# A change to a kernel

A Trainium2 kernel in raw Bass. Each change is traced through the code before it is run; then its result is given, and at the end why.

## The inputs

From the reference program:

~~~python
kernel_name = 'mk_xattn_ffn_d1_seqx_r8_a53ef8'
~~~

The reference program's inputs, by name, type and shape:

~~~text
x: float32 [16, 256, 128]
ctx_1024: float32 [16, 64, 128]
mask_BxS2_ik0: int32 [16, 64]
L0_xattn_Wq: float32 [128, 128]
L0_xattn_Wk: float32 [128, 128]
L0_xattn_Wv: float32 [128, 128]
L0_xattn_Wo: float32 [128, 128]
L0_ffn_gate_w: float32 [8, 128]
L0_ffn_wi_gate: float32 [8, 512, 128]
L0_ffn_wi_up: float32 [8, 512, 128]
L0_ffn_wo: float32 [8, 128, 512]
~~~

## The kernel

This version passes the check below. Parts that the changes do not touch are left out, as marked.

~~~python
from contextlib import ExitStack
import concourse.bass as bass
import numpy as np
from concourse import mybir
F32 = mybir.dt.float32
F32R = mybir.dt.float32r
BF16 = mybir.dt.bfloat16
I32 = mybir.dt.int32
ALU = mybir.AluOpType
ACT = mybir.ActivationFunctionType
AX = mybir.AxisListType
P = 128
B, LQ, LK, D = 16, 256, 64, 128
HEADS, DPH = 16, 8
GROUPS, HG = 4, 4
TOKENS = B * LQ
TILES = TOKENS // P
E, F, TOPK = 8, 512, 2
CAP = int(TOKENS / E * 1.25)
ESLOTS = TOPK * CAP
SLOTS = E * ESLOTS
STILES = ESLOTS // P
ROW = 132
EPS = 1e-5
BIG = float(2.0 ** 127)
SCALE = DPH ** -0.5
ONE_ROW = 96
NROW = ONE_ROW + 1 + HEADS
FT = F // P
CHUNKS = [(0, 4), (4, 3), (7, 3)]
KBUF = 4
VROW = 2 * 144
BLOCKS = [(0, 4), (4, 4), (8, 2), (10, 2), (12, 1), (13, 1), (14, 1), (15, 1)]
ROUTED = {first + n + 2: m for m, (first, n) in enumerate(BLOCKS)}
POINTS = [(0, 1), (2, 3), (4, 5), (6, 7), (8, 9), (10, 11), (), (), (), (12, 13), (14, 15), (16, 17, 18, 19, 20, 21)]
SENDS = {8: 3, 9: 3, 10: 2, 11: 3, 12: 3, 13: 3, 14: 3, 15: 3, 16: 3, 17: 2, 18: 2, 19: 2}
PLACED = 16 * 4 * HG
C_IDENT = 0
C_KMASK = C_IDENT + P
C_VMASK = C_KMASK + GROUPS * HG
C_REV = C_VMASK + 2 * P
C_BASE = C_REV + E
C_LIMIT = C_BASE + TOPK * E
C_TRASH = C_LIMIT + TOPK
C_TOKEN = C_TRASH + TILES * TOPK
C_TRI = C_TOKEN + TILES
NCONST = C_TRI + P
# ... lines 48 to 73 left out
def program(nc, x, ctx, mask, wq, wk, wv, wo, gate, wgu, wdn, const, empty, zeros, out):
    slots = nc.dram_tensor("slots", [SLOTS + TOPK * TOKENS, ROW], F32, kind="Internal").ap()
    x_t = x.rearrange("(t p) d -> p t d", p=P)
    out_t = out[0:TOKENS, :].rearrange("(t p) d -> p t d", p=P)
    with ExitStack() as stack:
        def sb(name, shape, dt=F32, where=stack):
            return where.enter_context(nc.sbuf_tensor(name, shape, dt))
        def sem(name):
            return stack.enter_context(nc.semaphore(name))
        X = sb("X", [P, TILES, D])
        C = sb("C", [P, NCONST])
        W_RAW = [sb(f"w_raw{v}", [P, 2 * F + FT * D]) for v in range(2)]
        W_HI = [sb(f"w_hi{v}", [P, 2 * F], F32R) for v in range(2)]
        W_LO = [sb(f"w_lo{v}", [P, 2 * F], F32R) for v in range(2)]
        XL = [sb(f"xl{v}", [P, STILES, ROW]) for v in range(2)]
        IDX = [sb(f"idx{v}", [P, STILES], I32) for v in range(2)]
        part1 = ExitStack()
        def s1(name, shape, dt=F32):
            return sb(name, shape, dt, part1)
        TRI = s1("tri", [P, P], BF16)
        ONES = s1("ones", [P, P], BF16)
        CTX = s1("ctx", [P, B, LK])
        CTXM = s1("ctxm", [P, B, LK])
        CTX_HI = s1("ctx_hi", [P, B * LK], F32R)
        CTX_LO = s1("ctx_lo", [P, B * LK], F32R)
        MASKI = s1("maski", [P, B, LK], I32)
        MASKF = s1("maskf", [P, B, LK])
        ANY = s1("any", [P, B])
        NW = D + GROUPS * 96
        WQK = s1("wqk", [P, NW])
        WQK_HI = s1("wqk_hi", [P, NW], F32R)
        WQK_LO = s1("wqk_lo", [P, NW], F32R)
        SEL_HI = s1("sel_hi", [P, GROUPS, 3, 32], F32R)
        SEL_LO = s1("sel_lo", [P, GROUPS, 3, 32], F32R)
        WV = s1("wv", [P, D])
        WO = s1("wo", [P, D])
        GATE = s1("gate", [P, E])
        KC = s1("kc", [P, B, GROUPS, LK])
        V2 = s1("v2", [P, B, VROW])
        STATS = s1("stats", [P, TILES, 6])
        MV = s1("mv", [P, TILES, 2])
        VE = s1("ve", [P, TILES])
        RSTD = s1("rstd", [P, TILES])
        HALF = s1("half", [P, TILES])
        XN = [s1(f"xn{v}", [P, 2, D]) for v in range(2)]
        XT_HI = [s1(f"xt_hi{v}", [P, LQ], F32R) for v in range(2)]
        XT_LO = [s1(f"xt_lo{v}", [P, LQ], F32R) for v in range(2)]
        Q_HI = s1("q_hi", [P, LQ], F32R)
        Q_LO = s1("q_lo", [P, LQ], F32R)
        QS = [s1(f"qs{v}", [P, GROUPS, LQ], F32R) for v in range(2)]
        KS = s1("ks", [P, KBUF, GROUPS, HG * LK], F32R)
        MNEG = [s1(f"mneg{v}", [P, 2, 1 + HEADS]) for v in range(2)]
        PROBS = [s1(f"probs{v}", [P, GROUPS, 2, LQ]) for v in range(2)]
        LOGD = s1("logd", [P, LQ])
        GUESS = s1("guess", [P, LQ])
        ERR = s1("err", [P, LQ])
        RNEG = s1("rneg", [P, LQ])
        AT = s1("at", [P, LQ])
# ... lines 132 to 135 left out
        RALL = s1("rall", [P, TILES, ROW])
        X2T = [s1(f"x2t{v}", [P, LQ]) for v in range(2)]
        LOGIT = s1("logit", [P, TILES, E])
# ... lines 139 to 141 left out
        TOP = s1("top", [P, 8, TOPK])
        CODE = s1("code", [P, 8, TOPK])
        OH = s1("oh", [P, 8, TOPK, E], BF16)
        SEEN = s1("seen", [P, TOPK * E], BF16)
        ADDED = s1("added", [P, TOPK * E])
        DELTA = s1("delta", [P, 8])
        EXPD = s1("expd", [P, 8])
        DEN = s1("den", [P, 8])
        LIMIT = s1("limit", [P, 8, TOPK])
        PAST = s1("past", [P, 8, TOPK], I32)
        TRASH = s1("trash", [P, TILES, TOPK], I32)
        SLOT = s1("slot", [P, TILES, TOPK], I32)
        part1.close()
        part2 = ExitStack()
        def s2(name, shape, dt=F32):
            return sb(name, shape, dt, part2)
        EX_HI = [s2(f"ex_hi{v}", [P, ESLOTS], F32R) for v in range(2)]
        EX_LO = [s2(f"ex_lo{v}", [P, ESLOTS], F32R) for v in range(2)]
        SG = [s2(f"sg{v}", [P, 512]) for v in range(2)]
        H = [s2(f"h{v}", [P, FT, 512]) for v in range(2)]
        YS = [s2(f"ys{v}", [P, 4, D]) for v in range(2)]
        part2.close()
        BANK = [stack.enter_context(nc.psum_tensor(f"bank{i}", [P, 512], F32)) for i in range(8)]
        MX, ST, QP, DEN_PS, M0, M1 = BANK[0:2], BANK[2:4], BANK[4], BANK[5], BANK[6], BANK[7]
        OUT_PS = ST[1]
        RANKS = DEN_PS[:, LQ:2 * LQ]
        K_PS = [MX[0], MX[1], QP, DEN_PS]
        GATE_PS, UP_PS, TB, Y_PS = BANK[0:2], BANK[2:4], BANK[4:6], BANK[6:8]
        const_in, mask_in, ctx_in, w_in = sem("const_in"), sem("mask_in"), sem("ctx_in"), sem("w_in")
        x_in = [sem(f"x_in{q}") for q in range(4)]
        ext_in, wqk_in = sem("ext_in"), sem("wqk_in")
        filled = sem("filled")
        raw_in = [sem(f"raw_in{v}") for v in range(2)]
        setup = sem("setup")
# ... lines 176 to 194 left out
        rk_used, slot_ready = sem("rk_used"), sem("slot_ready")
        sent = [sem(f"sent{v}") for v in range(2)]
        xl_in = [sem(f"xl_in{v}") for v in range(2)]
        w_hi_ready, w_ready = sem("w_hi_ready"), sem("w_ready")
        tb_full, ex_hi_ready, ex_ready, idx_ready = sem("tb_full"), sem("ex_hi_ready"), sem("ex_ready"), sem("idx_ready")
        g_full, u_full = sem("g_full"), sem("u_full")
        sg_ready, h_ready, dn_full, y_ready = sem("sg_ready"), sem("h_ready"), sem("dn_full"), sem("y_ready")
        returned = [sem(f"returned{v}") for v in range(2)]
        spare_in, stored = sem("spare_in"), sem("stored")
        IDENT = C[:, C_IDENT:C_IDENT + P]
        KMASK = C[:, C_KMASK:C_VMASK]
        VMASK = C[:, C_VMASK:C_REV].rearrange("p (s g c) -> p s g c", s=2, g=GROUPS)
        def over_batches(eng, step):
            for i in range(-1, B + 4):
                step(0, i)
        def has(it, off, ahead):
            return not isinstance(it, int) or 0 <= off + ahead < B
        def wait(eng, s, value):
            if not isinstance(value, int) or value > 0:
                eng.wait_ge(s, value)
        def held(eng, value):
            return value if isinstance(value, int) else eng.to_reg(value)
        def over_experts(eng, pair):
            pair(0, False)
            with eng.Fori(1, E // 2 - 1) as it:
                pair(it, False)
            pair(E // 2 - 1, True)
        RETURNS = [[sum(CHUNKS[m % 3][1] for m in range(n) if m % 2 == w) for w in range(2)] for n in range(7)]
        block = stack.enter_context(nc.Block())
        @block.sync
        def _(sp):
            sp.dma_start(MASKI[:].rearrange("p b k -> p (b k)"),
                         mask.rearrange("b k -> (b k)").rearrange("(a n) -> a n", a=1).to_broadcast([P, B * LK])
                         ).then_inc(mask_in, 16)
# ... lines 229 to 231 left out
            sp.dma_start(X[:, 0:8, :], x_t[:, 0:8, :]).then_inc(x_in[0], 16)
            sp.dma_start(C[:], const).then_inc(const_in, 16)
            sp.dma_start(WV[:], wv).then_inc(w_in, 16)
            for q in range(1, 4):
# ... lines 236 to 245 left out
            for v in range(2):
                sp.dma_start(W_RAW[v][:, 0:2 * F], wgu[v]).then_inc(raw_in[v], 16)
                sp.dma_start(W_RAW[v][:, 2 * F:], wdn[v]).then_inc(raw_in[v], 16)
            sp.wait_ge(k_used, 8)
            sp.wait_ge(ext_in, 64)
            def place_keys(j):
                b = slice(2 * j, 2 * j + 2)
                to = slice(2 * j % KBUF, 2 * j % KBUF + 2)
                done = keys_in[j % 2]
                sp.wait_ge(st_full, 4 * (2 * j - 2))
                for part in range(4):
                    for h in range(HG):
                        rows = slice(32 * part + DPH * h, 32 * part + DPH * h + DPH) if part < 3 else slice(ONE_ROW, ONE_ROW + 1)
                        sp.dma_start(KS[rows, to, :, h * LK:(h + 1) * LK].bitcast(F32), KC[rows, b, :, :]).then_inc(done, 16)
            def store_sums(i):
                sp.wait_ge(x1_ready, i + 1)
                sp.dma_start(out_t[:, 2 * i:2 * i + 2, :], X[:, 2 * i:2 * i + 2, :]).then_inc(stored, 16)
# ... lines 263 to 273 left out
            def pair(it, last):
                for v in range(2):
                    if last:
                        continue
                    sp.wait_ge(y_ready, 6 * it + 3 * v + 3)
                    e = 2 * it + (v + 2)
                    sp.dma_start(W_RAW[v][:, 0:2 * F], wgu[bass.ds(e, 1)].rearrange("a p f -> (a p) f")).then_inc(raw_in[v], 16)
                    sp.dma_start(W_RAW[v][:, 2 * F:], wdn[bass.ds(e, 1)].rearrange("a p f -> (a p) f")).then_inc(raw_in[v], 16)
                    sp.dma_start(XL[v][:], slots[bass.ds(e * ESLOTS, ESLOTS), :].rearrange("(t p) c -> p t c", p=P)
                                 ).then_inc(xl_in[v], 16)
# ... lines 284 to 289 left out
        def _(pool):
# ... lines 291 to 313 left out
            def inverse_deviation(part, tiles):
                pool.wait_ge(ve_ready, part)
                nc.gpsimd.tensor_tensor(RSTD[:, tiles], VE[:, tiles], HALF[:, tiles], ALU.pow).then_inc(rstd_ready, 1)
            inverse_deviation(1, slice(0, 8))
            pool.wait_ge(const_in, 16)
            pool.wait_ge(k_used, 8)
            pool.wait_ge(ext_in, 64)
            def spread_keys(i):
                nc.gpsimd.tensor_tensor(
                    KS[0:NROW, i].rearrange("p g (h k) -> p g h k", h=HG),
                    KC[0:NROW, i].unsqueeze(2).to_broadcast([NROW, GROUPS, HG, LK]),
                    KMASK[0:NROW].rearrange("p (g h) -> p g h", g=GROUPS).unsqueeze(3).to_broadcast([NROW, GROUPS, HG, LK]),
                    ALU.mult).then_inc(ks_ready, 1)
            def inverse_deviation2(it, off):
                i, u = 2 * it + off, off % 2
                wait(pool, ve2_ready, i - 1)
                nc.gpsimd.tensor_tensor(RSTD2[u][:], VE2[u][:], HALF[:, 0:2], ALU.pow).then_inc(rstd2_ready, 1)
            def send(tile):
                for k in range(TOPK):
                    nc.gpsimd.indirect_dma_start(
                        out=slots[:, :], out_offset=bass.IndirectOffsetOnAxis(ap=SLOT[:, tile, k:k + 1], axis=0),
                        in_=RALL[:, tile, :], in_offset=None).then_inc(sent[k], 16)
            def step(it, off):
                if has(it, off, -2):
# ... lines 338 to 344 left out
                for tile in range(first, first + SENDS.get(off, 0)):
                    if tile == 0:
                        pool.wait_ge(filled, 16 * E)
                    for m, (b0, n) in enumerate(BLOCKS):
                        if tile == 2 * b0:
                            pool.wait_ge(slot_ready, m + 1)
                    send(tile)
            over_batches(pool, step)
            def split_weights(e, v, loads):
                loaded, used = held(pool, 32 * loads), held(pool, 12 * e - 12)
                pool.wait_ge(const_in, 16)
                pool.wait_ge(raw_in[v], loaded)
                wait(pool, u_full, used)
                nc.gpsimd.tensor_copy(W_HI[v][:], W_RAW[v][:, 0:2 * F]).then_inc(w_hi_ready, 1)
                pool.wait_ge(w_hi_ready, e + 1)
                nc.gpsimd.tensor_tensor(W_LO[v][:], W_RAW[v][:, 0:2 * F], W_HI[v][:].bitcast(F32), ALU.subtract
                                        ).then_inc(w_ready, 1)
            def pair(it, last):
                for v in range(2):
                    if not (last and v == 1) and not (isinstance(it, int) and it == 0 and v == 0):
                        split_weights(2 * it + (v + 1), 1 - v, it + (v + 1))
                    for w in range(2):
                        wait(pool, returned[w], 160 * it + 16 * RETURNS[3 * v][w])
                    for c, (t0, nt) in enumerate(CHUNKS):
                        n = 3 * v + c
                        rows = held(pool, 6 * it + (n + 1))
                        pool.wait_ge(stored, 16 * B)
                        pool.wait_ge(y_ready, rows)
                        for t in range(nt):
                            j = t0 + t
                            nc.gpsimd.indirect_dma_start(
                                out=out[:, :],
                                out_offset=bass.IndirectOffsetOnAxis(ap=IDX[v][:, j:j + 1], axis=0),
                                in_=YS[n % 2][:, t, :], in_offset=None, compute_op=ALU.add).then_inc(returned[n % 2], 16)
            pool.wait_ge(spare_in, 16)
            over_experts(pool, pair)
        @block.scalar
        def _(act):
            nc.scalar.preload_act_table_set("natural_log_exp_and_others")
            act.wait_ge(wqk_in, 32)
            nc.scalar.copy(WQK_HI[:], WQK[:]).then_inc(wsplit, 1)
            act.wait_ge(setup, 3)
            nc.scalar.copy(CTX_HI[:], CTXM[:].rearrange("p b k -> p (b k)")).then_inc(ctx_split, 1)
            for n in range(8):
                g, half = n // 2, n % 2
                act.wait_ge(k_full, n + 1)
                nc.scalar.copy(KC[0:96, 8 * half:8 * half + 8, g, :].bitcast(F32R),
                               K_PS[n % 4][0:96, :].rearrange("p (b k) -> p b k", k=LK)).then_inc(k_hi, 1)
            def exps(it, off, c, j):
                i = 2 * it + (off + c)
                act.wait_ge(st_full, 4 * i + (j + 1))
                if j == 0:
                    wait(act, pv_full, i - 1)
                nc.scalar.activation(PROBS[(off + c) % 2][:, j].rearrange("p s q -> p (s q)"), ST[j % 2][:], ACT.Exp
                                     ).then_inc(p_ready, 1)
            def keep_values(n):
                act.wait_ge(v_full, n + 1)
                act.wait_ge(v2_clear, 1)
                for half in range(2):
                    rows = slice(LK * half, LK * half + LK)
                    to = V2[rows, 4 * n:4 * n + 4].rearrange("p b (s x) -> p b s x", s=2)[:, :, :, DPH * half:DPH * half + D]
                    ins = nc.scalar.copy(to.rearrange("p b s (g c) -> p b s g c", g=GROUPS)[:, :, :, :, 0:DPH],
                                         ST[n % 2][rows, :].rearrange("p (b g s f e) -> p b s g f e", b=4, g=GROUPS, s=2, f=2)[:, :, :, :, half, :])
                ins.then_inc(v_used, 1)
            def stack_queries(it, off, h):
                i, u = 2 * it + off, off % 2
                act.wait_ge(sel_full, 2 * i + (3 + h))
                if h == 0:
                    wait(act, st_full, 4 * i)
                nc.scalar.copy(QS[1 - u][0:96, 2 * h:2 * h + 2, :].rearrange("p g q -> p (g q)"), QP[0:96, :]).then_inc(qs_ready, 1)
            def step(it, off):
# ... lines 416 to 428 left out
                if has(it, off, 1):
                    act.wait_ge(q_full, i + 2)
                    nc.scalar.mul(Q_HI[:], M0[:, 0:LQ], SCALE).then_inc(qhi_ready, 1)
                if first:
                    keep_values(2)
                    keep_values(3)
                if has(it, off, -1):
                    act.wait_ge(den_full, i)
                    nc.scalar.activation(LOGD[:], DEN_PS[:, 0:LQ], ACT.Ln).then_inc(logd_ready, 1)
                if has(it, off, -2):
                    act.wait_ge(tx2_full, i - 1)
                    nc.scalar.copy(X2T[u][:], M1[:, 0:LQ]).then_inc(x2t_ready, 1)
                if has(it, off, -1):
                    act.wait_ge(logd_ready, i)
                    nc.scalar.activation(GUESS[:], LOGD[:], ACT.Exp, scale=-1.0).then_inc(guess_ready, 1)
                if has(it, off, 1):
                    stack_queries(it, off, 0)
                if off in ROUTED:
                    tiles = 2 * BLOCKS[ROUTED[off]][1]
                    act.wait_ge(delta_ready, ROUTED[off] + 1)
                    nc.scalar.activation(EXPD[:, 0:tiles], DELTA[:, 0:tiles], ACT.Exp).then_inc(expd_ready, 1)
                if has(it, off, 0):
                    act.wait_ge(mt_full, i + 1)
                    nc.scalar.copy(QS[u][ONE_ROW:NROW, :, :],
                                   M0[0:1 + HEADS, 0:LQ].unsqueeze(1).to_broadcast([1 + HEADS, GROUPS, LQ])).then_inc(aug_ready, 1)
                if has(it, off, 1):
                    stack_queries(it, off, 1)
                if has(it, off, 0):
                    exps(it, off, 0, 0)
                    exps(it, off, 0, 1)
                if off in (B + 1, B + 2):
                    v = off - B - 1
                    act.wait_ge(raw_in[v], 32)
                    nc.scalar.copy(W_HI[v][:], W_RAW[v][:, 0:2 * F]).then_inc(w_hi_ready, 1)
            over_batches(act, step)
            nc.scalar.preload_act_table_set("silu_and_others")
            def slots_hi(tn, v):
                for c, (t0, nt) in enumerate(CHUNKS):
                    act.wait_ge(tb_full, tn + (c + 1))
                    nc.scalar.copy(EX_HI[v][:, t0 * P:(t0 + nt) * P], TB[(3 * v + c) % 2][:, 0:nt * P]).then_inc(ex_hi_ready, 1)
            slots_hi(0, 0)
            def pair(it, last):
                for v in range(2):
                    for c, (t0, nt) in enumerate(CHUNKS):
                        for f in range(FT):
                            m = 12 * v + 4 * c + f
                            act.wait_ge(g_full, 24 * it + (m + 1))
                            wait(act, h_ready, 24 * it + (m - 1))
                            nc.scalar.activation(SG[m % 2][:, 0:nt * P], GATE_PS[m % 2][:, 0:nt * P], ACT.Silu).then_inc(sg_ready, 1)
                    if not (last and v == 1):
                        slots_hi(6 * it + (3 * v + 3), 1 - v)
            over_experts(act, pair)
        @block.tensor
        def _(pe):
            def product3(ps, hi, lo, m_hi, m_lo):
                nc.tensor.matmul(ps, hi, m_hi, start=True, stop=False)
                nc.tensor.matmul(ps, lo, m_hi, start=False, stop=False)
                return nc.tensor.matmul(ps, hi, m_lo, start=False, stop=True)
# ... lines 487 to 497 left out
            def row_scores(it, off, m):
                i, u = 2 * it + off, off % 2
                t, b = m // 2, m % 2
                if m == 0:
# ... lines 502 to 504 left out
                    else:
                        pe.wait_ge(keys_in[i // 2 % 2], PLACED * (i // 4))
                wait(pe, m_ready, 4 * i + (m - 1))
                for gg in range(2):
                    g = 2 * b + gg
                    mm = nc.tensor.matmul(MX[b][:, gg * HG * LK:(gg + 1) * HG * LK],
                                          QS[u][0:ONE_ROW + 1, g, t * P:(t + 1) * P], KS[0:ONE_ROW + 1, i % KBUF, g, :],
                                          start=True, stop=True)
                mm.then_inc(mx_full, 1)
            def scores(it, off, c, j):
                i, u = 2 * it + (off + c), (off + c) % 2
                if j == 0:
                    pe.wait_ge(aug_ready, i + 1)
                wait(pe, p_ready, 4 * i + (j - 1))
                if isinstance(it, int) and i == 0 and j < 2:
                    pe.wait_ge(v_used, 4)
                for s in range(2):
                    mm = nc.tensor.matmul(ST[j % 2][:, s * LQ:(s + 1) * LQ], KS[0:NROW, i % KBUF, j, s * P:(s + 1) * P],
                                          QS[u][0:NROW, j, :], start=True, stop=True)
                mm.then_inc(st_full, 1)
            def select(it, off, h):
                i = 2 * it + off
                if h == 0:
                    pe.wait_ge(qlo_ready, i + 2)
                wait(pe, qs_ready, 2 * i + (2 + h))
                for gg in range(2):
                    g = 2 * h + gg
                    ps = QP[0:96, gg * LQ:(gg + 1) * LQ]
                    nc.tensor.matmul(ps, SEL_HI[:, g].rearrange("p a c -> p (a c)"), Q_HI[:], start=True, stop=False)
                    mm = nc.tensor.matmul(ps, SEL_LO[:, g].rearrange("p a c -> p (a c)"), Q_LO[:], start=False, stop=True)
                mm.then_inc(sel_full, 1)
            def project_values(n):
                pe.wait_ge(w_in, 48)
                if n >= 2:
                    pe.wait_ge(v_used, n - 1)
                for b in range(4):
                    for copy in range(2):
                        mm = nc.tensor.matmul(ST[n % 2][copy * LK:(copy + 1) * LK, b * D:(b + 1) * D], CTX[:, 4 * n + b, :], WV[:],
                                              start=True, stop=True)
                mm.then_inc(v_full, 1)
            def values(it, off, what):
                i, v = off, (off + 1) % 2
                for s in range(2):
                    for g in range(GROUPS):
                        w = V2[:, i - 1, s * D + 32 * g:s * D + 32 * g + 32] if what == 0 else VMASK[:, s, g, :]
                        mm = nc.tensor.matmul((OUT_PS, DEN_PS)[what][32 * g:32 * g + 32, 0:LQ], w,
                                              PROBS[v][:, g, s, :], start=(s == 0), stop=(s == 1))
                return mm
            def rank(m):
                tiles, n = 2 * BLOCKS[m][1], TOPK * E
                pe.wait_ge(oh_ready, m + 1)
                wait(pe, rk_used, m)
                ranks = RANKS[:, 0:tiles * n]
                oh = OH[:, 0:tiles].rearrange("p t k e -> p t (k e)")
                nc.tensor.matmul(ranks, TRI[:], oh.rearrange("p t n -> p (t n)"), start=True, stop=False, skip_group_check=True)
                for t in range(tiles - 1):
                    nc.tensor.matmul(ranks[:, (t + 1) * n:], ONES[:], oh[:, t:t + 1, :].to_broadcast([P, tiles - 1 - t, n]),
                                     start=False, stop=False, skip_group_check=True)
                nc.tensor.matmul(ranks, ONES[:], SEEN[:].unsqueeze(1).to_broadcast([P, tiles, n]),
                                 start=False, stop=True, skip_group_check=True).then_inc(rk_full, 1)
            def step(it, off):
# ... lines 566 to 611 left out
                if has(it, off, 0):
                    pe.wait_ge(m_ready, 4 * i + 4)
                    for t in range(2):
                        mm = nc.tensor.transpose(M0[0:1 + HEADS, t * P:(t + 1) * P], MNEG[u][:, t, :], IDENT)
                    mm.then_inc(mt_full, 1)
                if has(it, off, -2):
                    pe.wait_ge(x2t_ready, i - 1)
                    for t in range(2):
                        mm = nc.tensor.matmul(M1[:, t * E:(t + 1) * E], X2T[u][:, t * P:(t + 1) * P], GATE[:], start=True, stop=True)
                    mm.then_inc(lg_full, 1)
                if has(it, off, 1):
                    select(it, off, 1)
                if has(it, off, -1):
# ... lines 625 to 627 left out
                    for t in range(2):
                        mm = nc.tensor.matmul(M1[:, t * D:(t + 1) * D], AT[:, t * P:(t + 1) * P], WO[:], start=True, stop=True)
                    mm.then_inc(wo_full, 1)
                if off in ROUTED:
                    rank(ROUTED[off])
# ... lines 633 to 635 left out
            over_batches(pe, step)
            def turn_slots(tn, loads, v, chunks):
                pe.wait_ge(xl_in[v], 16 * loads)
                for c in chunks:
                    t0, nt = CHUNKS[c]
                    wait(pe, ex_ready, tn + (c - 1))
                    for t in range(nt):
                        mm = nc.tensor.transpose(TB[(3 * v + c) % 2][:, t * P:(t + 1) * P], XL[v][:, t0 + t, 0:D], IDENT)
                    mm.then_inc(tb_full, 1)
            def down(it, n, v, nt):
                pe.wait_ge(h_ready, 24 * it + 4 * (n + 1))
                if n >= 2 or not isinstance(it, int):
                    wait(pe, y_ready, 6 * it + (n - 1))
                for t in range(nt):
                    for f in range(FT):
                        mm = nc.tensor.matmul(Y_PS[n % 2][:, t * D:(t + 1) * D], H[n % 2][:, f, t * P:(t + 1) * P],
                                              W_RAW[v][:, 2 * F + f * D:2 * F + (f + 1) * D], start=(f == 0), stop=(f == FT - 1))
                mm.then_inc(dn_full, 1)
            turn_slots(0, 1, 0, (0, 1, 2))
            def pair(it, last):
                for v in range(2):
                    pe.wait_ge(w_ready, 2 * it + (v + 1))
                    for c, (t0, nt) in enumerate(CHUNKS):
                        n = 3 * v + c
                        pe.wait_ge(ex_ready, 6 * it + (n + 1))
                        cols = slice(t0 * P, (t0 + nt) * P)
                        for f in range(FT):
                            m = 4 * n + f
                            for ps, w0, read, full in ((GATE_PS, 0, sg_ready, g_full), (UP_PS, F, h_ready, u_full)):
                                wait(pe, read, 24 * it + (m - 1))
                                w = slice(w0 + f * P, w0 + (f + 1) * P)
                                mm = product3(ps[m % 2][:, 0:nt * P], W_HI[v][:, w], W_LO[v][:, w], EX_HI[v][:, cols], EX_LO[v][:, cols])
                                mm.then_inc(full, 1)
                            if f == 1 and c > 0:
                                down(it, n - 1, v, CHUNKS[c - 1][1])
                    if not (last and v == 1):
                        turn_slots(6 * it + (3 * v + 3), it + (v + 1), 1 - v, (0, 1))
                    down(it, 3 * v + 2, v, CHUNKS[2][1])
                    if not (last and v == 1):
                        turn_slots(6 * it + (3 * v + 3), it + (v + 1), 1 - v, (2,))
            over_experts(pe, pair)
        @block.vector
        def _(dve):
            dve.wait_ge(mask_in, 16)
            nc.vector.tensor_copy(MASKF[:], MASKI[:]).then_inc(setup, 1)
            dve.wait_ge(setup, 1)
            nc.vector.tensor_reduce(ANY[:], MASKF[:], AX.X, ALU.max).then_inc(setup, 1)
            dve.wait_ge(setup, 2)
            dve.wait_ge(ctx_in, 16)
            any_b = ANY[:].unsqueeze(2).to_broadcast([P, B, LK])
            nc.vector.tensor_tensor(CTXM[:], CTX[:], any_b, ALU.mult).then_inc(setup, 1)
            dve.wait_ge(wsplit, 1)
            nc.vector.tensor_tensor(WQK_LO[:], WQK[:], WQK_HI[:].bitcast(F32), ALU.subtract).then_inc(wsplit, 1)
            dve.wait_ge(ctx_split, 1)
            nc.vector.tensor_tensor(CTX_LO[:], CTXM[:].rearrange("p b k -> p (b k)"), CTX_HI[:].bitcast(F32), ALU.subtract
                                    ).then_inc(ctx_split, 1)
            nc.vector.tensor_scalar(MASKF[:], MASKF[:], -1.0, BIG, ALU.add, ALU.mult).then_inc(setup, 1)
            dve.wait_ge(setup, 4)
            nc.vector.tensor_tensor(MASKF[:], MASKF[:], any_b, ALU.mult).then_inc(setup, 1)
            def statistics(first, last):
                for t in range(first, last):
                    if t % 8 == 0:
                        dve.wait_ge(x_in[t // 8], 16)
                    ins = nc.vector.bn_stats(STATS[:, t, :], X[:, t, :])
                return ins
            def mean_and_variance(first, last, steps):
                dve.wait_ge(setup, steps)
                for t in range(first, last):
                    ins = nc.vector.bn_aggr(MV[:, t, :], STATS[:, t, :])
                ins.then_inc(setup, 1)
                dve.wait_ge(setup, steps + 1)
                nc.vector.tensor_scalar(VE[:, first:last], MV[:, first:last, 1], EPS, None, ALU.add).then_inc(ve_ready, 1)
            statistics(0, 8).then_inc(setup, 1)
            mean_and_variance(0, 8, 6)
# ... lines 710 to 715 left out
            def norm(i, v):
                dve.wait_ge(rstd_ready, i // 4 + 1 if isinstance(i, int) else 4)
                wait(dve, tx_full, i - 1)
                xv, mv, rstd = X[:, bass.ds(2 * i, 2), :], MV[:, bass.ds(2 * i, 2), :], RSTD[:, bass.ds(2 * i, 2)]
                for t in range(2):
                    ins = nc.vector.tensor_scalar(XN[v][:, t, :], xv[:, t, :], mv[:, t, 0:1], rstd[:, t:t + 1], ALU.subtract, ALU.mult)
                ins.then_inc(xn_ready, 1)
            norm(0, 0)
            def row_max(it, off, m):
                i, u = 2 * it + off, off % 2
                t, b = m // 2, m % 2
                dve.wait_ge(mx_full, 4 * i + (m + 1))
                if m == 0:
                    wait(dve, mt_full, i - 1)
                nc.vector.tensor_reduce(MNEG[u][:, t, 1 + 8 * b:9 + 8 * b], MX[b][:].rearrange("p (h k) -> p h k", k=LK),
                                        AX.X, ALU.max, negate=True).then_inc(m_ready, 1)
            def link(m, done):
                dve.wait_ge(route_step, ROUTE * m + done)
# ... lines 734 to 753 left out
            ROUTE = 16
# ... lines 755 to 770 left out
            def place(m, part):
# ... lines 772 to 786 left out
                elif part == 4:
                    dve.wait_ge(rk_full, m + 1)
                    nc.vector.tensor_tensor(R3[:, 0:tiles], RANKS[:, 0:tiles * TOPK * E].rearrange("p (t n) -> p t n", t=tiles),
                                            OH[:, 0:tiles].rearrange("p t k e -> p t (k e)"), ALU.mult).then_inc(rk_used, 1)
                elif part == 5:
                    link(m, 13)
# ... lines 793 to 806 left out
            def routing(i, point):
                if i not in ROUTED:
                    return
                for part in POINTS[point]:
                    if part < 12:
                        choose(ROUTED[i], part)
                    else:
                        place(ROUTED[i], part - 12)
            def step(it, off):
                i, u = 2 * it + off, off % 2
                if off == B + 3:
                    for v in range(2):
                        dve.wait_ge(w_hi_ready, v + 1)
                        nc.vector.tensor_tensor(W_LO[v][:], W_RAW[v][:, 0:2 * F], W_HI[v][:].bitcast(F32), ALU.subtract).then_inc(w_ready, 1)
                if has(it, off, 0):
                    row_max(it, off, 0)
                if has(it, off, -2):
                    there = held(dve, 2 * i - 3)
                    dve.wait_ge(x_in[3], 16)
                    dve.wait_ge(ln2_step, there)
                    for t in range(2):
                        ins = nc.vector.bn_aggr(MV2[u][:, t, :], STATS2[u][:, t, :])
                    ins.then_inc(ln2_step, 1)
                if has(it, off, 1):
                    dve.wait_ge(xth_ready, i + 2)
                    nc.vector.tensor_tensor(XT_LO[1 - u][:], M0[:, 0:LQ], XT_HI[1 - u][:].bitcast(F32), ALU.subtract).then_inc(xtl_ready, 1)
                routing(i, 0)
                if has(it, off, -2):
                    dve.wait_ge(ln2_step, 2 * i - 2)
                    nc.vector.tensor_scalar(VE2[u][:], MV2[u][:, :, 1], EPS, None, ALU.add).then_inc(ve2_ready, 1)
                routing(i, 1)
                if has(it, off, 0):
                    row_max(it, off, 1)
                routing(i, 2)
                if has(it, off, 1):
                    dve.wait_ge(qhi_ready, i + 2)
                    wait(dve, sel_full, 2 * i + 2)
                    nc.vector.scalar_tensor_tensor(out=Q_LO[:], in0=M0[:, 0:LQ], scalar=SCALE, in1=Q_HI[:].bitcast(F32),
                                                   op0=ALU.mult, op1=ALU.subtract).then_inc(qlo_ready, 1)
                routing(i, 3)
                if has(it, off, -2):
# ... lines 848 to 887 left out
                if has(it, off, -1):
# ... lines 889 to 891 left out
                    for t in range(2):
                        ins = nc.vector.bn_stats(STATS2[1 - u][:, t, :], xv[:, t, :])
                    ins.then_inc(ln2_step, 1)
                routing(i, 11)
                if isinstance(it, int) and -1 <= off < 2:
# ... lines 897 to 900 left out
            def slots_lo(tn, v):
                for c, (t0, nt) in enumerate(CHUNKS):
                    cols = slice(t0 * P, (t0 + nt) * P)
                    dve.wait_ge(ex_hi_ready, tn + (c + 1))
                    nc.vector.tensor_tensor(EX_LO[v][:, cols], TB[(3 * v + c) % 2][:, 0:nt * P], EX_HI[v][:, cols].bitcast(F32),
                                            ALU.subtract).then_inc(ex_ready, 1)
            def tokens_of(v, loads):
                dve.wait_ge(xl_in[v], 16 * loads)
                nc.vector.tensor_copy(IDX[v][:], XL[v][:, :, D + 2]).then_inc(idx_ready, 1)
            def weigh(it, n, v):
                t0, nt = CHUNKS[n % 3]
                dve.wait_ge(dn_full, 6 * it + (n + 1))
                wait(dve, returned[n % 2], 160 * it + 16 * RETURNS[n][n % 2])
                for t in range(nt):
                    k = (t0 + t) * P // CAP
                    ins = nc.vector.tensor_scalar(YS[n % 2][:, t, :], Y_PS[n % 2][:, t * D:(t + 1) * D],
                                                  XL[v][:, t0 + t, D + k:D + k + 1], None, ALU.mult)
                ins.then_inc(y_ready, 1)
            slots_lo(0, 0)
            tokens_of(0, 1)
            def pair(it, last):
                for v in range(2):
                    for c, (t0, nt) in enumerate(CHUNKS):
                        n = 3 * v + c
                        for f in range(FT):
                            m = 4 * n + f
                            dve.wait_ge(sg_ready, 24 * it + (m + 1))
                            dve.wait_ge(u_full, 24 * it + (m + 1))
                            if f == 0:
                                wait(dve, dn_full, 6 * it + (n - 1))
                            nc.vector.tensor_tensor(H[n % 2][:, f, 0:nt * P], SG[m % 2][:, 0:nt * P], UP_PS[m % 2][:, 0:nt * P],
                                                    ALU.mult).then_inc(h_ready, 1)
                            if f == 2 and c > 0:
                                weigh(it, n - 1, v)
                    if not (last and v == 1):
                        slots_lo(6 * it + (3 * v + 3), 1 - v)
                    weigh(it, 3 * v + 2, v)
                    if not (last and v == 1):
                        for w in range(2):
                            wait(dve, returned[w], 160 * it + 16 * RETURNS[3 * v][w])
                        tokens_of(1 - v, it + (v + 1))
            over_experts(dve, pair)
def kernel(**inputs):
    import concourse.bacc as bacc
# ... lines 945 to 947 left out
    def stacked(w):
        g = w.reshape(D, GROUPS, 1, 32)
        return np.ascontiguousarray(np.broadcast_to(g, (D, GROUPS, 3, 32)).reshape(D, GROUPS * 96))
# ... lines 951 to 967 left out
    args = [nc.dram_tensor(f"in_{n}", v.shape, mybir.dt.from_np(v.dtype), kind="ExternalInput").ap() for n, v in arrays.items()]
    args.append(nc.dram_tensor("out", (TOKENS + ESLOTS, D), F32, kind="ExternalOutput").ap())
# ... lines 970 to 973 left out
~~~

## The check

Each version is built for the chip and then run in the instruction-level simulator with its race detector on. The run must end, and the outputs must be finite and agree with the reference within bounds. A version can fail by a data race, a semaphore race, a deadlock, NaN or inf, wrong values, a read of memory that it has not written, or a refusal by the build. The simulator fills memory that was never written with NaN and refuses most reads of bytes that still belong to an earlier tile. The race detector takes semaphore waits and drains, with what follows from them, as order. Queue order serves between TensorE's matmuls and transposes, except in the row-tile case below; on another engine it does not order a compute instruction's write after an earlier compute instruction's read, whatever the distance. It also counts as data races, when nothing orders them, two engines on one PSUM bank and 32-partition quadrant, reads included; two matmuls from different row tiles of one tiling mode into one bank and quadrant; and two Pool instructions in which different Q7 cores both read or both write the same 16 partitions, the cores being counted from each operand's start partition. A wait on an engine's compute instruction covers its earlier compute instructions. Most reads of SBUF or PSUM bytes last written under another tensor's name are refused, padding included.

## Change 1, to the kernel above

~~~diff
--- before.py
+++ after.py
@@ -28,6 +28,7 @@
 NROW = ONE_ROW + 1 + HEADS
 FT = F // P
 CHUNKS = [(0, 4), (4, 3), (7, 3)]
+WCOLS = 2 * F + FT * D
 KBUF = 4
 VROW = 2 * 144
 BLOCKS = [(0, 4), (4, 4), (8, 2), (10, 2), (12, 1), (13, 1), (14, 1), (15, 1)]
@@ -82,21 +83,23 @@
             return stack.enter_context(nc.semaphore(name))
         X = sb("X", [P, TILES, D])
         C = sb("C", [P, NCONST])
-        W_RAW = [sb(f"w_raw{v}", [P, 2 * F + FT * D]) for v in range(2)]
-        W_HI = [sb(f"w_hi{v}", [P, 2 * F], F32R) for v in range(2)]
-        W_LO = [sb(f"w_lo{v}", [P, 2 * F], F32R) for v in range(2)]
+        W_RAW = [sb(f"w_raw{v}", [P, WCOLS]) for v in range(2)]
+        W_HI = [sb(f"w_hi{v}", [P, WCOLS], F32R) for v in range(2)]
         XL = [sb(f"xl{v}", [P, STILES, ROW]) for v in range(2)]
         IDX = [sb(f"idx{v}", [P, STILES], I32) for v in range(2)]
+        part0 = ExitStack()
+        CTXM = sb("ctxm", [P, B, LK], F32, part0)
+        CTX_HI = sb("ctx_hi", [P, B * LK], F32R, part0)
+        CTX_LO = sb("ctx_lo", [P, B * LK], F32R, part0)
+        MASKI = sb("maski", [P, B, LK], I32, part0)
+        part0.close()
+        W_LO = [sb(f"w_lo{v}", [P, WCOLS], F32R) for v in range(2)]
         part1 = ExitStack()
         def s1(name, shape, dt=F32):
             return sb(name, shape, dt, part1)
         TRI = s1("tri", [P, P], BF16)
         ONES = s1("ones", [P, P], BF16)
         CTX = s1("ctx", [P, B, LK])
-        CTXM = s1("ctxm", [P, B, LK])
-        CTX_HI = s1("ctx_hi", [P, B * LK], F32R)
-        CTX_LO = s1("ctx_lo", [P, B * LK], F32R)
-        MASKI = s1("maski", [P, B, LK], I32)
         MASKF = s1("maskf", [P, B, LK])
         ANY = s1("any", [P, B])
         NW = D + GROUPS * 96
@@ -158,7 +161,10 @@
         EX_HI = [s2(f"ex_hi{v}", [P, ESLOTS], F32R) for v in range(2)]
         EX_LO = [s2(f"ex_lo{v}", [P, ESLOTS], F32R) for v in range(2)]
         SG = [s2(f"sg{v}", [P, 512]) for v in range(2)]
-        H = [s2(f"h{v}", [P, FT, 512]) for v in range(2)]
+        H = [s2(f"h{v}", [P, 512]) for v in range(2)]
+        H_HI = [s2(f"h_hi{v}", [P, FT, 512], F32R) for v in range(2)]
+        H_LO = [s2(f"h_lo{v}", [P, FT, 512], F32R) for v in range(2)]
+        YT = s2("yt", [P, 512])
         YS = [s2(f"ys{v}", [P, 4, D]) for v in range(2)]
         part2.close()
         BANK = [stack.enter_context(nc.psum_tensor(f"bank{i}", [P, 512], F32)) for i in range(8)]
@@ -166,7 +172,7 @@
         OUT_PS = ST[1]
         RANKS = DEN_PS[:, LQ:2 * LQ]
         K_PS = [MX[0], MX[1], QP, DEN_PS]
-        GATE_PS, UP_PS, TB, Y_PS = BANK[0:2], BANK[2:4], BANK[4:6], BANK[6:8]
+        GATE_PS, UP_PS, TB, YT_PS, Y_PS = BANK[0:2], BANK[2:4], BANK[4:6], BANK[6], BANK[7]
         const_in, mask_in, ctx_in, w_in = sem("const_in"), sem("mask_in"), sem("ctx_in"), sem("w_in")
         x_in = [sem(f"x_in{q}") for q in range(4)]
         ext_in, wqk_in = sem("ext_in"), sem("wqk_in")
@@ -198,7 +204,8 @@
         w_hi_ready, w_ready = sem("w_hi_ready"), sem("w_ready")
         tb_full, ex_hi_ready, ex_ready, idx_ready = sem("tb_full"), sem("ex_hi_ready"), sem("ex_ready"), sem("idx_ready")
         g_full, u_full = sem("g_full"), sem("u_full")
-        sg_ready, h_ready, dn_full, y_ready = sem("sg_ready"), sem("h_ready"), sem("dn_full"), sem("y_ready")
+        sg_ready, h_ready, hh_ready, hl_ready = sem("sg_ready"), sem("h_ready"), sem("hh_ready"), sem("hl_ready")
+        dn_full, yt_ready, y_full, y_ready = sem("dn_full"), sem("yt_ready"), sem("y_full"), sem("y_ready")
         returned = [sem(f"returned{v}") for v in range(2)]
         spare_in, stored = sem("spare_in"), sem("stored")
         IDENT = C[:, C_IDENT:C_IDENT + P]
@@ -219,6 +226,8 @@
             with eng.Fori(1, E // 2 - 1) as it:
                 pair(it, False)
             pair(E // 2 - 1, True)
+        def scattered(it, n):
+            return 160 * it + 16 * (RETURNS[n][n % 2] if n >= 0 else RETURNS[5][1] - 10)
         RETURNS = [[sum(CHUNKS[m % 3][1] for m in range(n) if m % 2 == w) for w in range(2)] for n in range(7)]
         block = stack.enter_context(nc.Block())
         @block.sync
@@ -350,21 +359,8 @@
                             pool.wait_ge(slot_ready, m + 1)
                     send(tile)
             over_batches(pool, step)
-            def split_weights(e, v, loads):
-                loaded, used = held(pool, 32 * loads), held(pool, 12 * e - 12)
-                pool.wait_ge(const_in, 16)
-                pool.wait_ge(raw_in[v], loaded)
-                wait(pool, u_full, used)
-                nc.gpsimd.tensor_copy(W_HI[v][:], W_RAW[v][:, 0:2 * F]).then_inc(w_hi_ready, 1)
-                pool.wait_ge(w_hi_ready, e + 1)
-                nc.gpsimd.tensor_tensor(W_LO[v][:], W_RAW[v][:, 0:2 * F], W_HI[v][:].bitcast(F32), ALU.subtract
-                                        ).then_inc(w_ready, 1)
             def pair(it, last):
                 for v in range(2):
-                    if not (last and v == 1) and not (isinstance(it, int) and it == 0 and v == 0):
-                        split_weights(2 * it + (v + 1), 1 - v, it + (v + 1))
-                    for w in range(2):
-                        wait(pool, returned[w], 160 * it + 16 * RETURNS[3 * v][w])
                     for c, (t0, nt) in enumerate(CHUNKS):
                         n = 3 * v + c
                         rows = held(pool, 6 * it + (n + 1))
@@ -459,7 +455,7 @@
                 if off in (B + 1, B + 2):
                     v = off - B - 1
                     act.wait_ge(raw_in[v], 32)
-                    nc.scalar.copy(W_HI[v][:], W_RAW[v][:, 0:2 * F]).then_inc(w_hi_ready, 1)
+                    nc.scalar.copy(W_HI[v][:], W_RAW[v][:]).then_inc(w_hi_ready, 1)
             over_batches(act, step)
             nc.scalar.preload_act_table_set("silu_and_others")
             def slots_hi(tn, v):
@@ -467,16 +463,55 @@
                     act.wait_ge(tb_full, tn + (c + 1))
                     nc.scalar.copy(EX_HI[v][:, t0 * P:(t0 + nt) * P], TB[(3 * v + c) % 2][:, 0:nt * P]).then_inc(ex_hi_ready, 1)
             slots_hi(0, 0)
+            def round_products(it, n, f, nt):
+                m = 4 * n + f
+                act.wait_ge(h_ready, 24 * it + (m + 1))
+                if f == 0:
+                    wait(act, dn_full, 6 * it + (n - 1))
+                nc.scalar.copy(H_HI[n % 2][:, f, 0:nt * P], H[m % 2][:, 0:nt * P]).then_inc(hh_ready, 1)
+            def keep_products(it, n):
+                nt = CHUNKS[n % 3][1]
+                act.wait_ge(dn_full, 6 * it + (n + 1))
+                wait(act, y_full, 6 * it + n)
+                nc.scalar.copy(YT[:, 0:nt * P], YT_PS[:, 0:nt * P]).then_inc(yt_ready, 1)
+            def weigh(it, n):
+                t0, nt = CHUNKS[n % 3]
+                v = n // 3 % 2
+                act.wait_ge(y_full, 6 * it + (n + 1))
+                wait(act, returned[n % 2], scattered(it, n))
+                for t in range(nt):
+                    k = (t0 + t) * P // CAP
+                    ins = nc.scalar.activation(YS[n % 2][:, t, :], Y_PS[:, t * D:(t + 1) * D], ACT.Copy,
+                                               scale=XL[v][:, t0 + t, D + k:D + k + 1])
+                ins.then_inc(y_ready, 1)
+            def round_weights(it, v):
+                act.wait_ge(raw_in[1 - v], 32 * it + 32 * (v + 1))
+                wait(act, dn_full, 6 * it + 3 * v)
+                nc.scalar.copy(W_HI[1 - v][:], W_RAW[1 - v][:]).then_inc(w_hi_ready, 1)
             def pair(it, last):
                 for v in range(2):
                     for c, (t0, nt) in enumerate(CHUNKS):
+                        n = 3 * v + c
+                        started = not (isinstance(it, int) and it == 0 and n == 0)
                         for f in range(FT):
-                            m = 12 * v + 4 * c + f
+                            m = 4 * n + f
+                            if f == 2 and started:
+                                keep_products(it, n - 1)
                             act.wait_ge(g_full, 24 * it + (m + 1))
                             wait(act, h_ready, 24 * it + (m - 1))
                             nc.scalar.activation(SG[m % 2][:, 0:nt * P], GATE_PS[m % 2][:, 0:nt * P], ACT.Silu).then_inc(sg_ready, 1)
+                            if f > 0:
+                                round_products(it, n, f - 1, nt)
+                        round_products(it, n, FT - 1, nt)
+                        if started:
+                            weigh(it, n - 1)
+                        if c == 0 and not (last and v == 1) and not (isinstance(it, int) and it == 0 and v == 0):
+                            round_weights(it, v)
                     if not (last and v == 1):
                         slots_hi(6 * it + (3 * v + 3), 1 - v)
+                if last:
+                    keep_products(it, 5)
+                    weigh(it, 5)
             over_experts(act, pair)
         @block.tensor
         def _(pe):
@@ -642,21 +677,30 @@
                     for t in range(nt):
                         mm = nc.tensor.transpose(TB[(3 * v + c) % 2][:, t * P:(t + 1) * P], XL[v][:, t0 + t, 0:D], IDENT)
                     mm.then_inc(tb_full, 1)
-            def down(it, n, v, nt):
-                pe.wait_ge(h_ready, 24 * it + 4 * (n + 1))
-                if n >= 2 or not isinstance(it, int):
-                    wait(pe, y_ready, 6 * it + (n - 1))
-                for t in range(nt):
-                    for f in range(FT):
-                        mm = nc.tensor.matmul(Y_PS[n % 2][:, t * D:(t + 1) * D], H[n % 2][:, f, t * P:(t + 1) * P],
-                                              W_RAW[v][:, 2 * F + f * D:2 * F + (f + 1) * D], start=(f == 0), stop=(f == FT - 1))
+            def down(it, n):
+                v, nt = n // 3 % 2, CHUNKS[n % 3][1]
+                pe.wait_ge(hl_ready, 24 * it + 4 * (n + 1))
+                wait(pe, yt_ready, 6 * it + n)
+                for f in range(FT):
+                    w = slice(2 * F + f * D, 2 * F + (f + 1) * D)
+                    ps, hi, lo = YT_PS[:, 0:nt * P], H_HI[n % 2][:, f, 0:nt * P], H_LO[n % 2][:, f, 0:nt * P]
+                    nc.tensor.matmul(ps, W_HI[v][:, w], hi, start=(f == 0), stop=False)
+                    nc.tensor.matmul(ps, W_LO[v][:, w], hi, start=False, stop=False)
+                    mm = nc.tensor.matmul(ps, W_HI[v][:, w], lo, start=False, stop=(f == FT - 1))
                 mm.then_inc(dn_full, 1)
+            def turn_back(it, n):
+                pe.wait_ge(yt_ready, 6 * it + (n + 1))
+                wait(pe, y_ready, 6 * it + n)
+                for t in range(CHUNKS[n % 3][1]):
+                    mm = nc.tensor.transpose(Y_PS[:, t * D:(t + 1) * D], YT[:, t * P:(t + 1) * P], IDENT)
+                mm.then_inc(y_full, 1)
             turn_slots(0, 1, 0, (0, 1, 2))
             def pair(it, last):
                 for v in range(2):
                     pe.wait_ge(w_ready, 2 * it + (v + 1))
                     for c, (t0, nt) in enumerate(CHUNKS):
                         n = 3 * v + c
+                        started = not (isinstance(it, int) and it == 0 and n == 0)
                         pe.wait_ge(ex_ready, 6 * it + (n + 1))
                         cols = slice(t0 * P, (t0 + nt) * P)
                         for f in range(FT):
@@ -666,13 +710,15 @@
                                 w = slice(w0 + f * P, w0 + (f + 1) * P)
                                 mm = product3(ps[m % 2][:, 0:nt * P], W_HI[v][:, w], W_LO[v][:, w], EX_HI[v][:, cols], EX_LO[v][:, cols])
                                 mm.then_inc(full, 1)
-                            if f == 1 and c > 0:
-                                down(it, n - 1, v, CHUNKS[c - 1][1])
+                            if f == 1 and started:
+                                down(it, n - 1)
+                            if f == 2 and started:
+                                turn_back(it, n - 1)
                     if not (last and v == 1):
-                        turn_slots(6 * it + (3 * v + 3), it + (v + 1), 1 - v, (0, 1))
-                    down(it, 3 * v + 2, v, CHUNKS[2][1])
-                    if not (last and v == 1):
-                        turn_slots(6 * it + (3 * v + 3), it + (v + 1), 1 - v, (2,))
+                        turn_slots(6 * it + (3 * v + 3), it + (v + 1), 1 - v, (0, 1, 2))
+                if last:
+                    down(it, 5)
+                    turn_back(it, 5)
             over_experts(pe, pair)
         @block.vector
         def _(dve):
@@ -817,7 +863,7 @@
                 if off == B + 3:
                     for v in range(2):
                         dve.wait_ge(w_hi_ready, v + 1)
-                        nc.vector.tensor_tensor(W_LO[v][:], W_RAW[v][:, 0:2 * F], W_HI[v][:].bitcast(F32), ALU.subtract).then_inc(w_ready, 1)
+                        nc.vector.tensor_tensor(W_LO[v][:], W_RAW[v][:], W_HI[v][:].bitcast(F32), ALU.subtract).then_inc(w_ready, 1)
                 if has(it, off, 0):
                     row_max(it, off, 0)
                 if has(it, off, -2):
@@ -907,17 +953,16 @@
             def tokens_of(v, loads):
                 dve.wait_ge(xl_in[v], 16 * loads)
                 nc.vector.tensor_copy(IDX[v][:], XL[v][:, :, D + 2]).then_inc(idx_ready, 1)
-            def weigh(it, n, v):
-                t0, nt = CHUNKS[n % 3]
-                dve.wait_ge(dn_full, 6 * it + (n + 1))
-                wait(dve, returned[n % 2], 160 * it + 16 * RETURNS[n][n % 2])
-                for t in range(nt):
-                    k = (t0 + t) * P // CAP
-                    ins = nc.vector.tensor_scalar(YS[n % 2][:, t, :], Y_PS[n % 2][:, t * D:(t + 1) * D],
-                                                  XL[v][:, t0 + t, D + k:D + k + 1], None, ALU.mult)
-                ins.then_inc(y_ready, 1)
             slots_lo(0, 0)
             tokens_of(0, 1)
+            def rest_of_products(it, n, f, nt):
+                m = 4 * n + f
+                dve.wait_ge(hh_ready, 24 * it + (m + 1))
+                nc.vector.tensor_tensor(H_LO[n % 2][:, f, 0:nt * P], H[m % 2][:, 0:nt * P], H_HI[n % 2][:, f, 0:nt * P].bitcast(F32),
+                                        ALU.subtract).then_inc(hl_ready, 1)
+            def rest_of_weights(it, v):
+                dve.wait_ge(w_hi_ready, 2 * it + (v + 2))
+                nc.vector.tensor_tensor(W_LO[1 - v][:], W_RAW[1 - v][:], W_HI[1 - v][:].bitcast(F32), ALU.subtract).then_inc(w_ready, 1)
             def pair(it, last):
                 for v in range(2):
                     for c, (t0, nt) in enumerate(CHUNKS):
@@ -926,16 +971,16 @@
                             m = 4 * n + f
                             dve.wait_ge(sg_ready, 24 * it + (m + 1))
                             dve.wait_ge(u_full, 24 * it + (m + 1))
-                            if f == 0:
-                                wait(dve, dn_full, 6 * it + (n - 1))
-                            nc.vector.tensor_tensor(H[n % 2][:, f, 0:nt * P], SG[m % 2][:, 0:nt * P], UP_PS[m % 2][:, 0:nt * P],
+                            wait(dve, hl_ready, 24 * it + (m - 1))
+                            nc.vector.tensor_tensor(H[m % 2][:, 0:nt * P], SG[m % 2][:, 0:nt * P], UP_PS[m % 2][:, 0:nt * P],
                                                     ALU.mult).then_inc(h_ready, 1)
-                            if f == 2 and c > 0:
-                                weigh(it, n - 1, v)
+                            if f > 0:
+                                rest_of_products(it, n, f - 1, nt)
+                        rest_of_products(it, n, FT - 1, nt)
+                        if c == 0 and not (last and v == 1) and not (isinstance(it, int) and it == 0 and v == 0):
+                            rest_of_weights(it, v)
                     if not (last and v == 1):
                         slots_lo(6 * it + (3 * v + 3), 1 - v)
-                    weigh(it, 3 * v + 2, v)
-                    if not (last and v == 1):
                         for w in range(2):
                             wait(dve, returned[w], 160 * it + 16 * RETURNS[3 * v][w])
                         tokens_of(1 - v, it + (v + 1))
~~~

### Trace

1. Hunks in order.
 - `WCOLS = 2 * F + FT * D` = 1536.
 - W_RAW keeps its width; W_HI grows from 1024 to 1536 columns; W_LO likewise, and moves.
 - New stack `part0` holds CTXM, CTX_HI, CTX_LO, MASKI and closes before W_LO and part1 are allocated.
 - H shrinks to two [P, 512] buffers; H_HI, H_LO and YT are new.
 - Bank 6 becomes YT_PS, bank 7 the single Y_PS.
 - Semaphores hh_ready, hl_ready, yt_ready and y_full are added, and the helper `scattered`.
 - Pool: `split_weights` goes, and with it the loop `wait(pool, returned[w], ...)`.
 - ACT: full-width W_HI copy, round_products, keep_products, weigh, round_weights.
 - PE: down is transposed with three products; turn_back is new; turn_slots regrouped.
 - DVE: full-width W_LO, rest_of_products, rest_of_weights; weigh removed.

2. part0 in bytes per partition, offsets from its base: CTXM 16·64·4 = 4096 at 0, CTX_HI at 4096, CTX_LO at 8192, MASKI 12288 to 16384. After `part0.close()` these bytes are free, in the way that part1's are freed for part2. W_LO takes 2·1536·4 = 12288, exactly the first three tensors. Part1 then begins at 12288: TRI 256 bytes, ONES 256, CTX 4096 (12800 to 16896). So MASKI shares bytes with TRI, ONES and most of CTX.

3. Does anything order MASKI against CTX? MASKI is written by the first sync DMA and read by `nc.vector.tensor_copy(MASKF[:], MASKI[:])` after `mask_in`. CTX is filled at startup under `ctx_in`; DVE needs it at `dve.wait_ge(ctx_in, 16)` directly after the mask reduction. The load's own line is left out, and the diff adds no wait there. A load that waited for `setup` ≥ 1 would be safe, but formerly the two had separate bytes, so such a wait had no purpose. The Trainium skill's DMA page says that two DMAs are unordered even on one queue unless the completion semaphore is waited on. This is a strong suspicion of a race, resting partly on an unseen line.

4. W_LO over CTXM, CTX_HI, CTX_LO: written by DVE at `off == B + 3`, after `row_max` has waited on `mx_full` for all batches, and so after the PE key products. ACT's CTXM read is covered by `ctx_split`. Every column is written before PE reads it under `w_ready`. Closed.

5. Part2 sizes: EX 20480, SG 4096, H 4096, H_HI 16384, H_LO 16384, YT 2048, YS 4096. H_LO now reaches HALF, whose last Pool read precedes DVE's uses of the second-norm results; YS ends at 67584, within QS, whose readers are long finished. These extensions show no new live overlap in the printed lines.

6. Weights. `round_weights(it, v)` waits for `raw_in` 32·(it + v + 1): for it = 0, v = 1 that is 64 on buffer 0, its second load of two DMAs. `dn_full` ≥ 6·it + 3·v covers every down product of the expert that used buffer 1−v. DVE's remainder waits on `w_hi_ready` 2·it + v + 2: 3 for it = 0, v = 1, after the two initial copies. Consistent, and it = 3, v = 1 is skipped.

7. Hidden products. H[m%2] is rewritten after `hl_ready` ≥ m−1, so the remainder of m−2 has read it, and with it ACT's rounding. H_HI[n%2] is rewritten after `dn_full` ≥ n−1, covering down(n−2). H_LO follows `hh_ready`. Closed.

8. Down path as a deadlock question, n = 1. PE at f = 1 needs `hl_ready` 4, all from chunk 0. ACT at f = 2 runs keep_products(0), needing `dn_full` 1, which PE produces before f = 2. PE's turn_back(0) at f = 2 needs `yt_ready` 1, then raises y_full 1; ACT's weigh(0) follows at the chunk's end. PE's g_full for f = 2 precedes turn_back and needs only sg_ready ≥ 5. No cycle. On the last trip, down(5) and keep_products(5), weigh(5) pair up after the loop.

9. Bank ownership: YT_PS is rewritten after `yt_ready` ≥ n; YT after `y_full` ≥ n; Y_PS after `y_ready` ≥ n. PE-to-ACT handoffs on banks 6 and 7 are closed. The scaled Copy reads PSUM, writes SBUF fp32 and takes a [P, 1] scale, a form the ScalarE page describes.

10. `scattered(it, -1)`: RETURNS[5][1] is 3 + 4 = 7, less 10 gives −3, so 160·it − 48. Chunk 5 of the previous pair reuses YS[1] after its odd chunks 1 and 3, 7 scatters in that trip. Correct.

11. The removed Pool wait. Formerly, before each expert, Pool waited for both returned semaphores at 160·it + 16·RETURNS[3·v][w]: for it = 0, v = 1, RETURNS[3] = [7, 3], so 112 and 48. That separated one expert's accumulating scatters into `out` from the next's. Now only `y_ready` and `stored` stand before them. Does something else give this order?

12. Run expert 1's first chunk, n = 3. Pool waits for `y_ready` ≥ 4. ACT's weigh(3) waits for returned[1] ≥ 16·3, covering chunk 1 only. Chunk 2 belongs to returned[0], which weigh(2) took to 16·4 for chunk 0. DVE's tokens_of in the v = 0 trip waits for RETURNS[0], which is zero. No wait therefore covers chunk 2's three scatters (returned[0] at 112) before chunk 3's are issued. The first wait for 112 is weigh(4).

13. Do these touch the same rows? With TOPK = 2 a token goes to two experts, so rows of chunk 2 of expert 0 can recur in chunk 3 of expert 1. The same gap recurs at each expert boundary: n = 6 waits for returned[0] through chunk 4, leaving chunk 5 on returned[1] open. The Trainium skill's DMA page says an accumulate reads and later writes its destination with nothing holding the bytes, so a second accumulate must wait for the first's semaphore. Being issued from one Pool queue gives no such order. This is an unordered pair of DRAM accesses.

14. Weighing: the printed lines show the cross-expert accumulate race, unordered at every expert boundary; the MASKI overlap is probably another, and met earlier, at startup. Both are the same kind. The MASKI overlap could instead surface as a refused read of foreign bytes, a lesser possibility. The forecast is a data race.

Verdict before the run: it fails with a data race (chance of passing: 4 in 100).

### Result

The version failed with a data race.

~~~text
RaceCondition: Single-core race (core 0)
WRITE(ctx) without proper synchronization with prior op WRITE(maski) that updates mask_in to 16, but this WRITE only waited on mask_in >= 0. Both are SDMA packets (numbered per (queue, engine) ring, over the whole run, in the order their producers registered them): prior is packets on HWDGE queue of SP (qSPDynamicHW) engines 0,1,2,3,4,5,6,7,8,9,10,11,12,13,14,15 (#0 on engine 0); current is packets on HWDGE queue of SP (qSPDynamicHW) engines 0,1,2,3,4,5,6,7,8,9,10,11,12,13,14,15 (#1 on engine 0): same ring (engine 0), but no packet from #0 up to (not including) #1 carries DMB or WB, and a bit  [cut]
Prior Instruction I-52 :  SP DMACopy out=[dt.int32@maski_set:[[1024, 128], [1, 1024]]] in=[dt.int32@in_mask_set:[[0, 128], [1, 1024]]] queue=qSPDynamicHW mode=Copy oob_is_err=True cce_op=AluOpType.bypass single_packet=False ant_dge_precooked=True  update:S[mask_in]+=16
Current Instruction I-53 :  SP DMACopy out=[dt.float32@ctx_set:[[1024, 128], [1, 1024]]] in=[dt.float32@in_ctx_set:[[1024, 128], [1, 1024]]] queue=qSPDynamicHW mode=Copy oob_is_err=True cce_op=AluOpType.bypass single_packet=False ant_dge_precooked=True  update:S[ctx_in]+=16
~~~

## Trying a fix

Step 3 found this fault: I-52 fills maski and I-53 fills ctx on one SP queue, while I-53 waited only for mask_in >= 0. MASKI needs bytes outside CTX. Steps 11 to 13 name a second fault: Pool's deleted returned waits, which separated the experts' accumulating scatters.

~~~diff
--- before.py
+++ after.py
@@ -92,5 +92,4 @@
         CTX_HI = sb("ctx_hi", [P, B * LK], F32R, part0)
         CTX_LO = sb("ctx_lo", [P, B * LK], F32R, part0)
-        MASKI = sb("maski", [P, B, LK], I32, part0)
         part0.close()
         W_LO = [sb(f"w_lo{v}", [P, WCOLS], F32R) for v in range(2)]
@@ -155,4 +154,5 @@
         TRASH = s1("trash", [P, TILES, TOPK], I32)
         SLOT = s1("slot", [P, TILES, TOPK], I32)
+        MASKI = s1("maski", [P, B, LK], I32)
         part1.close()
         part2 = ExitStack()
@@ -362,4 +362,6 @@
             def pair(it, last):
                 for v in range(2):
+                    for w in range(2):
+                        wait(pool, returned[w], 160 * it + 16 * RETURNS[3 * v][w])
                     for c, (t0, nt) in enumerate(CHUNKS):
                         n = 3 * v + c
~~~

MASKI at the end of part1 shares no bytes with CTX or part2, and part0 becomes exactly the 12288 bytes of W_LO. The part1 peak stays 4096 bytes below the passing kernel's. Pool's waits count only scatters that it has already issued, so they add no cycle. The remaining risk is a hidden fault in the new part2 overlaps, the scaled Copy or an unprinted line. Chance of passing: 84 in 100.

The patched version passed the check.

The pass confirms that the three hunks together leave no fault that the check reports; the patched version was not run on a chip. The first two hunks cure the overlap and give up only MASKI's byte reuse, which puts the part1 peak 4096 bytes above the failing version's. `W_LO` still reuses the other three buffers. Pool's `returned[w]` wait takes back one deleted loop and holds each expert's scatters until the earlier expert's have landed. That hunk was not run alone, so the need for it is not proven by a run.

## Why change 1 failed

The rule comes from the message and the Trainium skill's DMA page: writes of two DMAs on one ring are ordered by the completion semaphore, not by issue. Before the change, separate live bytes in part1 protected MASKI and CTX.

On a chip either write may land last, and CTX may overwrite the mask before `nc.vector.tensor_copy(MASKF[:], MASKI[:])` reads it.

The trace in hindsight. The forecast was right. Steps 2 and 3 decided it: the offsets recount exactly. Step 3 rested on the left-out CTX load; the message settles that doubt. Step 14 gave the accumulate gap as the surer finding but said that the MASKI overlap is met earlier, as it was. The gap of steps 11 to 13 recounts: chunk 2 brings `returned[0]` to 112, and nothing printed waits for that before chunk 3's scatters. No run showed it, as the first race ended the run; the patched version closes it with the `returned[w]` loop.

To carry over. When startup buffers move into a scope that closes early, add up which later tensor lands on each one, and check that its writes, by a DMA or by an engine, are ordered after the earlier tensor's writes and all of its reads. When a block is removed, check what each wait removed with it was ordering.
